# A change to a kernel

A Trainium2 kernel in raw Bass. Each change is traced through the code before it is run; then its result is given, and at the end why.

## The inputs

The reference program's inputs, by name, type and shape:

~~~text
x: float32 [2, 512, 512]
ctx_1024: float32 [2, 8192, 512]
mask_SxS2_bk0: bool [512, 8192]
L0_xattn_Wq: float32 [512, 512]
L0_xattn_bq: float32 [512]
L0_xattn_Wk: float32 [512, 512]
L0_xattn_bk: float32 [512]
L0_xattn_Wv: float32 [512, 512]
L0_xattn_bv: float32 [512]
L0_attn_W_dq: float32 [512, 128]
L0_attn_W_uq: float32 [128, 512]
L0_attn_W_dkv: float32 [512, 128]
L0_attn_W_uk: float32 [128, 512]
L0_attn_W_uv: float32 [128, 512]
L0_attn_W_o: float32 [512, 512]
L0_ffn_sim_matrix: float32 [512, 16]
L0_ffn_gates: float32 [16]
L0_ffn_q_proj: float32 [16, 512, 128]
L0_ffn_k_proj: float32 [16, 512, 128]
L0_ffn_v_proj: float32 [16, 512, 128]
L0_ffn_o_proj: float32 [16, 128, 512]
~~~

## The kernel

This version passes the check below. Parts that the changes do not touch are left out, as marked.

~~~python
from contextlib import ExitStack
import concourse.bass as bass
from concourse import mybir
F32 = mybir.dt.float32
F32R = mybir.dt.float32r
I32 = mybir.dt.int32
U8 = mybir.dt.uint8
ALU = mybir.AluOpType
ACT = mybir.ActivationFunctionType
AX = mybir.AxisListType
P = 128
B, S, D = 2, 512, 512
KEYS = 8192
NT = B * S // P
QT = S // P
DC = D // P
# ... lines 17 to 19 left out
NH, DK = 16, 32
DCQ = 128
E, H = 16, 128
EPS = 1e-5
BIG = 1e30
LOWEST = -3e38
# ... lines 26 to 29 left out
    def sb(self, name, shape, dt=F32):
        return self.ctx.enter_context(self.nc.sbuf_tensor(name, shape, dt))
    def sem(self, name):
        return self.ctx.enter_context(self.nc.semaphore(name))
def chained(eng, sem):
    count = [0]
    def link(ins):
        count[0] += 1
        ins.then_inc(sem, 1)
        eng.wait_ge(sem, count[0])
    return link
def apart(eng, waited):
    eng.sem_inc(waited, 1)
def layernorm_stats(dve, link, x, stats, mv, varp, rows_ready=None):
# ... lines 44 to 48 left out
        ins = dve.bn_aggr(mv[:, t, :], stats[:, t, :])
    link(ins)
    return dve.tensor_scalar(varp[:], mv[:, :, 1], EPS, None, ALU.add)
def queries(nc, T, io):
    with ExitStack() as ctx:
        m = Mem(nc, ctx)
        ps, x, ident = T["ps"], T["x"], T["ident"]
        wThi, wTlo = T["ghi"], T["glo"]
        xn = T["acc"]
        mask = m.sb("mask_rows", [P, 2, KEYS], U8)
        wraw, wvraw = m.sb("wraw", [P, 2, DC, D]), m.sb("wv_raw", [P, DC, D])
        Mhi, Mlo = m.sb("M_hi", [P, DC, D], F32R), m.sb("M_lo", [P, DC, D], F32R)
        xnThi, xnTlo = m.sb("xnT_hi", [P, DC, B * S], F32R), m.sb("xnT_lo", [P, DC, B * S], F32R)
        brows, dot, colsum = m.sb("bias_rows", [P, 2, D]), m.sb("dot", [P, D]), m.sb("colsum", [P, 2 * DC])
        wgcol, bb = m.sb("g_bias", [P, DC]), m.sb("bb", [P, 1])
        chl = m.sb("wqbk_halves", [P, DC, 2], F32R)
        cpair, csum = m.sb("c_pair", [P, NT, 2]), m.sb("c_sum", [P, NT])
        stats, mv = m.sb("stats", [P, NT, 6]), m.sb("mv", [P, NT, 2])
        varp, std, rstd = (m.sb(n, [P, NT]) for n in ("varp", "std", "rstd"))
        red, act_f = m.sb("red", [P, QT, NB]), m.sb("act_f", [P, NB])
# ... lines 69 to 75 stand in the diff
        mask_in = [m.sem("mask_in0"), m.sem("mask_in1")]
        ones_set, ident_set = m.sem("ones_set"), m.sem("ident_set")
        pool_step, dve_step = m.sem("a_pool_step"), m.sem("a_dve_step")
        var_ready, std_ready, xn_ready = m.sem("var_ready"), m.sem("std_ready"), m.sem("xn_ready")
# ... lines 80 to 86 left out
        with nc.Block() as block:
            @block.sync
            def _(sp):
                sp.dma_start(wraw[:, 0], io["Wq"].rearrange("(c p) e -> p c e", p=P)).then_inc(w_in[0], 16)
                sp.dma_start(x[:], io["x"].rearrange("b (t p) d -> p (b t) d", p=P)).then_inc(x_in, 16)
                sp.dma_start(wraw[:, 1], io["Wk"].rearrange("(c p) e -> p c e", p=P)).then_inc(w_in[1], 16)
                for i, n in enumerate(("bq", "bk")):
                    sp.dma_start(brows[:, i], io[n].rearrange("(a d) -> a d", a=1).to_broadcast([P, D])).then_inc(b_in, 16)
                sp.dma_start(bv[:], io["bv"].rearrange("(a d) -> a d", a=1).to_broadcast([P, D])).then_inc(bv_in, 16)
# ... lines 96 to 106 left out
            def _(pool):
                link = chained(pool, pool_step)
                link(pool.memset(ident[:], 0.0))
                pool.affine_select(out=ident[:], in_=ident[:], compare_op=ALU.not_equal, fill=1.0, base=0,
                                   pattern=[[-1, P]], channel_multiplier=1).then_inc(ident_set, 1)
                link(pool.memset(lower[:], 0.0))
                link(pool.affine_select(out=lower[:], in_=lower[:], compare_op=ALU.is_ge, fill=1.0, base=0,
# ... lines 114 to 125 stand in the diff
                pool.wait_ge(wv_in, 16)
                link(pool.tensor_copy(T["Wvhi"][:], wvraw[:]))
                pool.tensor_tensor(T["Wvlo"][:], wvraw[:], T["Wvhi"][:].bitcast(F32), ALU.subtract).then_inc(pool_step, 1)
            @block.scalar
            def _(act):
                def weights_hi(i):
                    act.wait_ge(w_turned, i + 1)
                    act.copy(wThi[:, i // 2, (i % 2) * 512:(i % 2) * 512 + 512], ps[:, i % 2]).then_inc(w_hi, 1)
# ... lines 134 to 139 left out
                for i in range(DC):
                    act.wait_ge(m_ready, i + 1)
                    act.activation(Mhi[:, i], ps[:, 2 + i % 2], ACT.Copy, scale=XSCALE).then_inc(m_hi, 1)
                    for t in (2 * i, 2 * i + 1):
                        act.wait_ge(x_turned, t + 1)
                        act.copy(xnThi[:, :, t * P:(t + 1) * P], ps[:, t % 2].rearrange("p (c r) -> p c r", c=DC)).then_inc(x_hi, 1)
                act.wait_ge(bias_ready, 1)
                for i in range(2 * DC):
                    half, j = divmod(i, DC)
                    act.wait_ge(g_ready, i + 1)
                    act.activation(T["ghi"][:, j, half * 512:half * 512 + 512], ps[:, 5 + i % 2], ACT.Identity,
                                   bias=wgcol[:, j:j + 1], scale=1.0).then_inc(g_hi, 1)
            @block.vector
            def _(dve):
                link = chained(dve, dve_step)
                link(dve.memset(T["ones"][:], 1.0))
                def weights_lo(i):
                    dve.wait_ge(w_hi, i + 1)
                    at = slice((i % 2) * 512, (i % 2) * 512 + 512)
# ... lines 159 to 175 left out
                def dots(which):
                    for j in range(DC):
                        link(dve.tensor_tensor_reduce(out=dot[:], in0=wraw[:, 1 - which, j], in1=brows[:, which], scale=1.0,
                                                      scalar=0.0, op0=ALU.mult, op1=ALU.add,
                                                      accum_out=colsum[:, which * DC + j:which * DC + j + 1]))
# ... lines 181 to 183 left out
                for i in range(DC):
# ... lines 185 to 187 left out
                    for t in (2 * i, 2 * i + 1):
                        dve.wait_ge(x_hi, t + 1)
                        at = slice(t * P, (t + 1) * P)
# ... lines 191 to 291 left out
def cross_attention(nc, T, io):
    with ExitStack() as ctx:
        m = Mem(nc, ctx)
        ps, ident, ghi, glo, live = T["ps"], T["ident"], T["ghi"], T["glo"], T["live"]
# ... lines 296 to 303 left out
        p = m.sb("probs", [P, 2, KB])
        pThi = m.sb("probsT_hi", [P, 2, KB], F32R)
        pTlo = m.sb("probsT_lo", [P, 2, KB], F32R)
        rmax, mnew, nb, dm = (m.sb(n, [P, NT]) for n in ("rmax", "mnew", "nb", "dm"))
# ... lines 308 to 316 left out
        p_ready, corr_ready = m.sem("p_ready"), m.sem("corr_ready")
        pt_ready, pthi_ready, ptlo_ready = m.sem("pt_ready"), m.sem("pt_hi_ready"), m.sem("pt_lo_ready")
        pv_ready, acc_done, l_done = m.sem("pv_ready"), m.sem("acc_done"), m.sem("l_done")
        SCORE, PT, PV, TURN = 0, 2, 4, 6
# ... lines 321 to 335 left out
        with nc.Block() as block:
# ... lines 337 to 343 left out
                def load(r):
                    b = sp.value_load(live[0:1, bass.ds(r, 1)], min_val=0, max_val=NB - 1)
                    first = isinstance(r, int)
                    for s in range(B):
                        if not first:
                            sp.wait_ge(turned[s], r * DC + DC)
                            apart(sp, T["waited"])
                            sp.wait_ge(split[s], r * 2 + 2)
                            apart(sp, T["waited"])
                        sp.dma_start(raw[:, s], context[s, b]).then_inc(ctx_in[s], 16)
                        if s == 0:
                            if not first:
                                sp.wait_ge(bias_ready, r + 1)
                                apart(sp, T["waited"])
                            sp.dma_start(mask[:], masks[b]).then_inc(mblk_in, 16)
# ... lines 359 to 417 left out
                def value(r, u):
                    s = u // QT
                    if u % QT == 0:
                        pe.wait_ge(split[s], r * 2 + 2)
                    pe.wait_ge(ptlo_ready, r * NT + u + 1)
                    pe.wait_ge(acc_done, r * NT + u - 1)
                    n = 0
                    for k in range(KC):
                        for a, b in ((pThi, chi), (pTlo, chi), (pThi, clo)):
                            ins = pe.matmul(ps[:, PV + u % 2], a[:, u % 2, k * P:(k + 1) * P], b[:, s, k],
                                            start=n == 0, stop=n == 3 * KC - 1)
                            n += 1
                    ins.then_inc(pv_ready, 1)
# ... lines 431 to 454 left out
                def probs(r, u):
                    act.wait_ge(nb_ready, r * 2 * NT + 2 * u + 2)
                    if u == 0:
                        act.wait_ge(acc_done, r * NT)
                        act.wait_ge(l_done, r * NT)
                    act.activation(p[:, u % 2], p[:, u % 2], ACT.Exp, bias=nb[:, u:u + 1], scale=1.0,
                                   accum_out=rsum[:, u:u + 1]).then_inc(p_ready, 1)
                    act.activation(corr[:, u:u + 1], dm[:, u:u + 1], ACT.Exp).then_inc(corr_ready, 1)
# ... lines 463 to 478 left out
            def _(dve):
# ... lines 480 to 491 left out
                def row_max(r, u):
                    if u == 0:
                        dve.wait_ge(bias_ready, r + 1)
                        dve.wait_ge(corr_ready, r * NT)
                    dve.wait_ge(score_ready, r * NT + u + 1)
                    dve.wait_ge(pt_ready, r * NT + u - 1)
                    apart(dve, T["waited"])
                    dve.tensor_tensor_reduce(out=p[:, u % 2], in0=ps[:, SCORE + u % 2], in1=bias[:, u % QT],
                                             scale=1.0, scalar=LOWEST, op0=ALU.add, op1=ALU.max,
                                             accum_out=rmax[:, u:u + 1]).then_inc(score_read, 1)
                    dve.wait_ge(score_read, r * NT + u + 1)
                    dve.scalar_tensor_tensor(out=mnew[:, u:u + 1], in0=rmax[:, u:u + 1], scalar=c[:, u:u + 1],
                                             in1=m_run[:, u:u + 1], op0=ALU.add, op1=ALU.max).then_inc(m_step, 1)
                    dve.wait_ge(m_step, r * 2 * NT + 2 * u + 1)
                    dve.tensor_tensor(nb[:, u:u + 1], c[:, u:u + 1], mnew[:, u:u + 1], ALU.subtract).then_inc(nb_ready, 1)
                    dve.tensor_tensor(dm[:, u:u + 1], m_run[:, u:u + 1], mnew[:, u:u + 1],
                                      ALU.subtract).then_inc(nb_ready, 1)
                    dve.wait_ge(nb_ready, r * 2 * NT + 2 * u + 2)
                    dve.tensor_copy(m_run[:, u:u + 1], mnew[:, u:u + 1]).then_inc(m_step, 1)
                def probs_lo(r, u):
                    dve.wait_ge(pthi_ready, r * NT + u + 1)
                    dve.tensor_tensor(pTlo[:, u % 2], ps[:, PT + u % 2], pThi[:, u % 2].bitcast(F32),
                                      ALU.subtract).then_inc(ptlo_ready, 1)
                def accumulate(r, u):
                    dve.wait_ge(corr_ready, r * NT + u + 1)
                    dve.wait_ge(p_ready, r * NT + u + 1)
                    dve.scalar_tensor_tensor(out=l_run[:, u:u + 1], in0=l_run[:, u:u + 1], scalar=corr[:, u:u + 1],
                                             in1=rsum[:, u:u + 1], op0=ALU.mult, op1=ALU.add).then_inc(l_done, 1)
                    dve.wait_ge(pv_ready, r * NT + u + 1)
                    dve.scalar_tensor_tensor(out=acc[:, u], in0=acc[:, u], scalar=corr[:, u:u + 1],
                                             in1=ps[:, PV + u % 2], op0=ALU.mult, op1=ALU.add).then_inc(acc_done, 1)
# ... lines 523 to 534 left out
                for g in range(DC):
                    context_lo(1, 0, g)
                taken(dve, step)
def latents(nc, T, io):
# ... lines 539 to 545 stand in the diff
        wlo = [m.sb(f"W_{n}_lo", [P, D], F32R) for n in ("uq", "uk", "uv")]
        seen, lsum, linv, scale = (m.sb(n, [P, NT]) for n in ("seen", "lsum", "linv", "scale"))
        stats, mv = m.sb("stats2", [P, NT, 6]), m.sb("mv2", [P, NT, 2])
# ... lines 549 to 561 left out
        with nc.Block() as block:
            @block.gpsimd
            def _(pool):
                pool.wait_ge(T["weights_in"], T["weights_total"])
                for n, w in enumerate(("uq", "uk", "uv")):
                    pool.tensor_copy(whi[n][:], T[w][:]).then_inc(w_split, 1)
                    pool.wait_ge(w_split, 2 * n + 1)
                    pool.tensor_tensor(wlo[n][:], T[w][:], whi[n][:].bitcast(F32), ALU.subtract).then_inc(w_split, 1)
            @block.scalar
            def _(act):
                def acc_hi(t):
# ... lines 573 to 575 left out
                    act.copy(aThi[:, t % 2], ps[:, t % 2].rearrange("p (c r) -> p c r", c=DC)).then_inc(a_hi, 1)
# ... lines 577 to 587 left out
                for i in range(4):
                    half, which = divmod(i, 2)
# ... lines 590 to 599 left out
            def _(dve):
# ... lines 601 to 627 left out
                for i in range(4):
                    half, which = divmod(i, 2)
                    at = slice(half * 512, half * 512 + 512)
# ... lines 631 to 633 left out
                for n, (which, c, half) in enumerate(GROUPS):
                    at = slice(half * 512, half * 512 + 512)
                    dve.wait_ge(qk_hi, n + 1)
                    dve.tensor_tensor(T["qkT"][which][1][:, c, at], ps[:, n % 4], T["qkT"][which][0][:, c, at].bitcast(F32),
                                      ALU.subtract).then_inc(qk_lo, 1)
            @block.tensor
            def _(pe):
# ... lines 641 to 672 left out
                for i in range(4):
                    half, which = divmod(i, 2)
                    pe.wait_ge(x_copied, (half + 1) * QT)
                    if i >= 2:
                        pe.wait_ge(llo_ready, i - 1)
                    for d in range(DC):
                        at = slice(d * B * S + half * 512, d * B * S + half * 512 + 512)
# ... lines 680 to 684 left out
                for n, (which, c, half) in enumerate(GROUPS):
                    pe.wait_ge(llo_ready, 2 * half + which + 1)
                    if n >= 4:
                        pe.wait_ge(qk_lo, n - 3)
                    for k, (a, b) in enumerate(halves):
                        ins = pe.matmul(ps[:, n % 4], (whi, wlo)[a][which][:, c * P:(c + 1) * P],
                                        l[b][:, which, half * 512:half * 512 + 512], start=k == 0, stop=k == 2)
                    ins.then_inc(qk_ready, 1)
                    if n % 2:
                        t = n // 2
                        pe.wait_ge(llo_ready, 2 + 2 * (t // QT))
                        if t >= 2:
                            pe.wait_ge(val_copied, t - 1)
                        for k, (a, b) in enumerate(halves):
                            ins = pe.matmul(ps[:, 4 + t % 2], l[a][:, 1, t * P:(t + 1) * P], (whi, wlo)[b][2][:],
                                            start=k == 0, stop=k == 2)
# ... lines 701 to 934 stand in the diff
        m = Mem(nc, ctx)
        ps, x, ident, w, y = T["ps"], T["x"], T["ident"], T["w"], T["y"]
        oT = T["acc"][:].rearrange("p t d -> p (t d)").rearrange("p (c r) -> p c r", c=DC)
        inv, chunked = m.sb("sums_inv", [P, P]), m.sb("sums_inv_chunked", [P, DC, P])
        chunkh = [m.sb(f"sums_inv_{h}", [P, DC, P], F32R) for h in ("hi", "lo")]
        RING = 3
        oThi, oTlo = m.sb("oT_hi", [P, RING, DC, P], F32R), m.sb("oT_lo", [P, RING, DC, P], F32R)
        stats, mv = m.sb("stats3", [P, NT, 6]), m.sb("mv3", [P, NT, 2])
        varp, std, rstd = (m.sb(n, [P, NT]) for n in ("varp3", "std3", "rstd3"))
        xn = m.sb("xn3", [P, 2, D])
# ... lines 945 to 953 left out
        L, L2, key, sel1, sel2, put, on, g, ex = (m.sb(n, [P, NT, E]) for n in (
            "logits", "logits2", "key", "sel1", "sel2", "put", "on", "gated", "gate_exp"))
# ... lines 956 to 969 left out
        TURN, LOGITS, COLSQ, SPREAD, OUT = 0, 2, 3, 4, 6
# ... lines 971 to 973 left out
        def rows(a):
            return a[:].unsqueeze(2).to_broadcast([P, NT, E])
        def cols(a):
            return a[:].unsqueeze(1).to_broadcast([P, NT, E])
        with nc.Block() as block:
            @block.sync
            def _(sp):
# ... lines 981 to 994 left out
            def _(pool):
# ... lines 996 to 1170 left out
                def output(t):
                    pe.wait_ge(o_lo, t + 1)
                    if t >= 2:
                        pe.wait_ge(x_ready, t - 1)
                    o, wo, n = (oThi, oTlo), (T["Wohi"], T["Wolo"]), 0
                    for d in range(DC):
                        for a, b in halves:
                            ins = pe.matmul(ps[:, OUT + t % 2], o[a][:, t % RING, d], wo[b][:, d], start=n == 0,
                                            stop=n == 3 * DC - 1)
                            n += 1
                    ins.then_inc(out_ready, 1)
# ... lines 1182 to 1232 left out
def expert_attention(nc, T, io, out):
    SC = float(H) ** -0.5
# ... lines 1235 to 1237 left out
    with ExitStack() as ctx:
        m = Mem(nc, ctx)
        ps, x, ident, w, y = T["ps"], T["x"], T["ident"], T["w"], T["y"]
        qkT = m.sb("qkT", [P, 2, B * S])
        p, pT = m.sb("y_probs", [P, 2, S]), m.sb("y_probsT", [P, 2, S])
        rmax, nb, rsum, rinv = (m.sb("y_" + n, [P, NT]) for n in ("max", "nb", "sum", "inv"))
# ... lines 1244 to 1248 left out
        s_ready, r_ready, nb_ready, p_ready = m.sem("ys_ready"), m.sem("yr_ready"), m.sem("ynb_ready"), m.sem("yp_ready")
        pt_ready, pt_copied, pv_ready, o_ready = m.sem("ypt_ready"), m.sem("ypt_copied"), m.sem("ypv_ready"), m.sem("yo_ready")
        o_turned, o_hi, o_lo = m.sem("yo_turned"), m.sem("yo_hi"), m.sem("yo_lo")
        unit_ready, added, set_aside, aside_added = (m.sem(n) for n in ("unit_ready", "unit_added", "set_aside", "aside_added"))
        x_ready, stored = m.sem("x3_ready"), m.sem("stored")
        SCORE, TURN, PT, PV, UNIT = 0, 2, 3, 4, 5
        UNITS = [(2 * pair + i, e) for pair in range(NT // 2) for e in range(E) for i in range(2)]
# ... lines 1256 to 1267 left out
        with nc.Block() as block:
# ... lines 1269 to 1318 left out
                def unit(n):
                    t, e = UNITS[n]
                    if e == 0:
                        pe.wait_ge(o_lo, t + 1)
                        pe.wait_ge(qk_copied, 2 * B)
                    if n >= 3:
                        if by_act[n - 3]:
                            pe.wait_ge(set_aside, acts[n - 3])
                        else:
                            pe.wait_ge(added, dves[n - 3])
                    for i, (a, b) in enumerate(((ohi, T["ohi"]), (olo, T["ohi"]), (ohi, T["olo"]))):
                        ins = pe.matmul(ps[:, UNIT + n % 3], a[:, t], b[:, e], start=i == 0, stop=i == 2)
                    ins.then_inc(unit_ready, 1)
                schedule(round_, unit)
            @block.scalar
            def _(act):
# ... lines 1335 to 1357 left out
                def unit(n):
                    t, e = UNITS[n]
                    if by_act[n]:
                        act.wait_ge(unit_ready, n + 1)
                        if t >= 2 and e == 1:
                            act.wait_ge(aside_added, (t - 1) * (NA - 1))
                        act.activation(aside[:, t % 2, e // ASIDE], ps[:, UNIT + n % 3], ACT.Copy,
                                       scale=w[:, t, e:e + 1]).then_inc(set_aside, 1)
                schedule(round_, unit)
            @block.gpsimd
            def _(pool):
                def unit(n):
                    t, e = UNITS[n]
                    if by_act[n] and e >= ASIDE:
                        k, i = e // ASIDE, t % 2
                        pool.wait_ge(set_aside, acts[n])
                        if k == 1:
                            if t >= 2:
                                pool.wait_ge(x_ready, t - 1)
                            pool.tensor_tensor(aside_sum[:, i], aside[:, i, 0], aside[:, i, 1], ALU.add).then_inc(aside_added, 1)
                        else:
                            pool.wait_ge(aside_added, (t - i) * (NA - 1) + 2 * (k - 2) + i + 1)
                            pool.tensor_tensor(aside_sum[:, i], aside_sum[:, i], aside[:, i, k], ALU.add).then_inc(aside_added, 1)
                schedule(lambda i, part: None, unit)
            @block.vector
            def _(dve):
                last_add = {}
                def round_(i, part):
# ... lines 1386 to 1397 left out
                    if part == 3 and i >= 3:
                        u = i - 3
                        dve.wait_ge(o_hi, u + 1)
                        dve.tensor_tensor(olo[:, u], ps[:, TURN, 0:P], ohi[:, u].bitcast(F32), ALU.subtract).then_inc(o_lo, 1)
                def other_experts(t):
                    dve.wait_ge(added, last_add[t])
                    dve.wait_ge(aside_added, (t - t % 2) * (NA - 1) + 2 * (NA - 2) + t % 2 + 1)
                    dve.tensor_tensor(x[:, t], x[:, t], aside_sum[:, t % 2], ALU.add).then_inc(x_ready, 1)
                def unit(n):
                    t, e = UNITS[n]
                    if not by_act[n]:
                        dve.wait_ge(unit_ready, n + 1)
                        if e > 0:
                            dve.wait_ge(added, last_add[t])
                        dve.scalar_tensor_tensor(out=x[:, t], in0=ps[:, UNIT + n % 3], scalar=w[:, t, e:e + 1], in1=x[:, t],
                                                 op0=ALU.mult, op1=ALU.add).then_inc(added, 1)
                        last_add[t] = dves[n]
                    if e == 3 and t % 2 and t >= 3:
                        other_experts(t - 3)
                        other_experts(t - 2)
# ... lines 1418 to 1420 left out
def program(nc, io, out):
    with ExitStack() as ctx:
        m = Mem(nc, ctx)
        T = {"ps": ctx.enter_context(nc.psum_tensor("ps", [P, 8, 512], F32))}
        T["x"] = m.sb("x", [P, NT, D])
        T["ident"] = m.sb("ident", [P, P])
        T["ones"] = m.sb("ones", [P, P])
        T["waited"] = m.sem("waited")
        T["weights_in"], T["weights_total"] = m.sem("weights_in"), 5 * 16
        T["acc"] = m.sb("acc", [P, NT, D])
        T["Wvhi"], T["Wvlo"] = m.sb("Wv_hi", [P, DC, D], F32R), m.sb("Wv_lo", [P, DC, D], F32R)
        T["Wohi"], T["Wolo"] = T["Wvhi"], T["Wvlo"]
# ... lines 1433 to 1439 stand in the diff
            T["uq"], T["uk"], T["uv"] = (latent_weights[:, 2 + i] for i in range(3))
            with ExitStack() as front:
                m = Mem(nc, front)
                T["ghi"], T["glo"] = m.sb("g_hi", [P, DC, B * S], F32R), m.sb("g_lo", [P, DC, B * S], F32R)
                T["c"] = m.sb("c", [P, NT])
                T["live"] = m.sb("live", [P, NB + 2], I32)
# ... lines 1446 to 1455 stand in the diff
            T["xnhi"], T["xnlo"] = m.sb("xn3T_hi", [P, DC, B * S], F32R), m.sb("xn3T_lo", [P, DC, B * S], F32R)
            T["ohi"], T["olo"] = m.sb("O_hi", [P, E, D], F32R), m.sb("O_lo", [P, E, D], F32R)
            T["w"], T["y"] = m.sb("w", [P, NT, E]), T["acc"][:, :, 0:3 * H]
            experts(nc, T, io)
            expert_attention(nc, T, io, out)
_INS = {"x": "x", "ctx": "ctx_1024", "mask": "mask_SxS2_bk0", "Wq": "L0_xattn_Wq", "bq": "L0_xattn_bq",
        "Wk": "L0_xattn_Wk", "bk": "L0_xattn_bk", "Wv": "L0_xattn_Wv", "bv": "L0_xattn_bv", "dq": "L0_attn_W_dq",
        "uq": "L0_attn_W_uq", "dkv": "L0_attn_W_dkv", "uk": "L0_attn_W_uk", "uv": "L0_attn_W_uv", "Wo": "L0_attn_W_o",
# ... lines 1464 to 1481 left out
~~~

## The check

Each version is built for the chip and then run in the instruction-level simulator with its race detector on. The run must end, and the outputs must be finite and agree with the reference within bounds. A version can fail by a data race, a semaphore race, a deadlock, NaN or inf, wrong values, a read of memory that it has not written, or a refusal by the build. The simulator fills memory that was never written with NaN and refuses most reads of bytes that still belong to an earlier tile. The race detector takes semaphore waits and drains, with what follows from them, as order. Queue order serves between TensorE's matmuls and transposes, except in the row-tile case below; on another engine it does not order a compute instruction's write after an earlier compute instruction's read, whatever the distance. It also counts as data races, when nothing orders them, two engines on one PSUM bank and 32-partition quadrant, reads included; two matmuls from different row tiles of one tiling mode into one bank and quadrant; and two Pool instructions in which different Q7 cores both read or both write the same 16 partitions, the cores being counted from each operand's start partition. A wait on an engine's compute instruction covers its earlier compute instructions. Most reads of SBUF or PSUM bytes last written under another tensor's name are refused, padding included.

## Change 1, to the kernel above

~~~diff
--- before.py
+++ after.py
@@ -69,7 +69,6 @@
         lower, grid = m.sb("lower", [P, NB, NB]), m.sb("grid", [P, NB, NB])
         iota_i, iota, rank, number = m.sb("iota_i", [P, NB], I32), m.sb("iota", [P, NB]), m.sb("rank", [P, NB]), m.sb("number", [P, NB])
         order, total = m.sb("order", [P, NB]), m.sb("total", [P, 1])
-        closed = m.sb("closed_raw", [P, 2, P])
         bv, bv_in = m.sb("bv_rows", [P, D]), m.sem("bv_in")
         x_in, b_in, wv_in = m.sem("x_in"), m.sem("b_in"), m.sem("wv_in")
         w_in = [m.sem("wq_in"), m.sem("wk_in")]
@@ -114,12 +113,6 @@
                                         pattern=[[-1, NB], [1, NB]], channel_multiplier=0))
                 link(pool.iota(iota_i[:], pattern=[[1, NB]], base=0, channel_multiplier=0))
                 pool.tensor_copy(iota[:], iota_i[:]).then_inc(ones_set, 1)
-                link(pool.memset(closed[:], 0.0))
-                for i, sign in enumerate((1, -1)):
-                    link(pool.affine_select(out=closed[:, i], in_=closed[:, i], compare_op=ALU.is_ge, fill=-BIG, base=0,
-                                            pattern=[[sign, P]], channel_multiplier=-sign))
-                link(pool.tensor_copy(T["closed"][:], closed[:]))
-                link(pool.tensor_copy(T["ident_r"][:], ident[:]))
                 pool.wait_ge(xn_ready, NT)
                 pool.wait_ge(bv_in, 16)
                 link(pool.tensor_tensor(x[:], x[:], bv[:].unsqueeze(1).to_broadcast([P, NT, D]), ALU.add))
@@ -539,7 +532,7 @@
     with ExitStack() as ctx:
         m = Mem(nc, ctx)
         ps, x, ident, acc = T["ps"], T["x"], T["ident"], T["acc"]
-        xn, xnT = T["o"], T["v"]
+        xn, xnT = m.sb("xn2", [P, NT, D]), T["v"]
         aThi, aTlo = m.sb("accT_hi", [P, 2, DC, P], F32R), m.sb("accT_lo", [P, 2, DC, P], F32R)
         lhi, llo = m.sb("lat_hi", [P, 2, B * S], F32R), m.sb("lat_lo", [P, 2, B * S], F32R)
         whi = [m.sb(f"W_{n}_hi", [P, D], F32R) for n in ("uq", "uk", "uv")]
@@ -701,234 +694,241 @@
                         ins.then_inc(val_ready, 1)
 def heads(nc, T, io):
     HC = P // DK
-    STEPS = NH // HC
     SC = float(DK) ** -0.5
     AHEAD = 2
     UNITS = [(b, g) for b in range(B) for g in range(3)]
-    TILES = ((0,), (1,), (2, 3))
+    PARTS = (((0, 0, 0),), ((1, 512, 0),), ((3, 896, 0), (2, 1024, P)))
+    SPAN = ((0, 512), (512, 384), (896, 384))
+    COLUMN = {kt: at for part in PARTS for kt, at, _ in part}
     NU = len(UNITS)
+    RING = 3
+    PAIRS = NH // 2
     LOADS = 6 * 16
     with ExitStack() as ctx:
         m = Mem(nc, ctx)
         ps, ident = T["ps"], T["ident"]
         q3 = [m.sb(f"q3_{j}", [3 * DK + 2, B * S], F32R) for j in range(HC)]
         k3 = [m.sb(f"k3_{j}", [3 * DK + 2, B * S], F32R) for j in range(HC)]
-        closed_r, ident_r = T["closed"], T["ident_r"]
-        pT = [[m.sb(f"head_probsT{b}{g}", [P, (512, 384, 384)[g]]) for g in range(3)] for b in range(B)]
+        pT = [m.sb(f"head_probsT{i}", [P, B, 1280])[:] for i in range(RING - 1)]
+        pT.append(T["latent"][:].rearrange("p a d -> p (a d)").rearrange("p (b n) -> p b n", b=B))
         rmax = m.sb("head_max", [P, 2, NT])
+        tri, closed_r, ident_r = m.sb("tri", [P, S]), m.sb("closed", [P, P], F32R), m.sb("ident_twice", [P, 2, P], F32R)
         mrow = [[m.sb(f"max_row_{h}{j}", [NT, P], F32R) for h in ("hi", "lo")] for j in range(2)]
-        vh = m.sb("head_v", [P, 2, NT, DK + 1])
+        hb = m.sb("head_sum_rows", [P, 2, S])
         wraw, same = T["Wo"], m.sb("same", [P, HC * NT])
         oT = T["acc"][:].rearrange("p t d -> p (t d)").rearrange("p (c r) -> p c r", c=DC)
-        sums_of = T["o"][:].rearrange("p t d -> p (t d)").rearrange("p (c r) -> p c r", c=DC)
-        pool_step, const_set, wo_in = m.sem("d_pool_step"), m.sem("head_consts"), m.sem("wo_in")
-        ones_set, sums_in = m.sem("k_ones_set"), m.sem("sums_in")
+        pool_step, tri_set, wo_in, wo_split = m.sem("d_pool_step"), m.sem("tri_set"), m.sem("wo_in"), m.sem("wo_split")
+        ones_set, sums_in = m.sem("k_ones_set"), [m.sem("sums_in0"), m.sem("sums_in1")]
         qk_in = [m.sem(f"qk_in{j}") for j in range(HC)]
         max_in = [m.sem(f"max_in{j}") for j in range(HC)]
-        row_ready, row_read, max_turned, max_split = (m.sem(n) for n in ("row_ready", "row_read", "max_turned", "max_split"))
-        unit_ready, p_ready, v_set = m.sem("unit_ready"), m.sem("hp_ready"), m.sem("head_v_set")
-        pv_ready, o_copied, l_read = m.sem("hpv_ready"), m.sem("ho_copied"), m.sem("hl_read")
+        row_ready, row_read, max_turned = m.sem("row_ready"), m.sem("row_read"), m.sem("max_turned")
+        max_hi, max_lo = m.sem("max_hi"), m.sem("max_lo")
+        unit_ready, p_ready = m.sem("unit_ready"), m.sem("hp_ready")
+        pv_ready, o_copied, l_copied = m.sem("hpv_ready"), m.sem("ho_copied"), m.sem("hl_copied")
         ROW, UNIT, TURN, PV = 0, 2, 5, 6
-        def chunk(r, k):
-            return bass.ds(r + (k // HC - 1), 1)
-        def steps(eng, body):
-            with eng.Fori(1, STEPS) as r:
-                body(r, 2 * HC)
-            body(STEPS, HC)
         with nc.Block() as block:
             @block.sync
             def _(sp):
                 order = ((0, 0, 1), (0, 1, 0))
-                def load(r, k):
-                    j = k % HC
-                    sp.wait_ge(unit_ready, r * (HC * NU) + (k - HC + 1) * NU)
-                    apart(sp, T["waited"])
+                def load(h):
+                    c, j = divmod(h, HC)
+                    if h >= HC:
+                        sp.wait_ge(unit_ready, (h - HC + 1) * NU)
                     for which in range(2):
                         for i in range(3):
-                            src = T["qkT"][which][order[which][i]][j * DK:(j + 1) * DK, chunk(r, k)]
+                            src = T["qkT"][which][order[which][i]][j * DK:(j + 1) * DK, c]
                             sp.dma_start((q3, k3)[which][j][i * DK:(i + 1) * DK].bitcast(F32),
-                                         src.rearrange("p a b -> p (a b)").bitcast(F32)).then_inc(qk_in[j], 16)
-                def max_rows(r, k):
-                    j = k % HC
-                    sp.wait_ge(max_split, r * (2 * HC) + 2 * (k + 1))
-                    apart(sp, T["waited"])
-                    for h in range(2):
-                        sp.dma_start(q3[j][3 * DK + h:3 * DK + h + 1].bitcast(F32), mrow[k % 2][h][:].bitcast(F32)).then_inc(max_in[j], 16)
-                for k in range(AHEAD + 1):
-                    load(1, k)
+                                         src.bitcast(F32)).then_inc(qk_in[j], 16)
+                def max_rows(h):
+                    j = h % HC
+                    sp.wait_ge(max_lo, h + 1)
+                    for i in range(2):
+                        sp.dma_start(q3[j][3 * DK + i:3 * DK + i + 1].bitcast(F32),
+                                     mrow[h % 2][i][:].bitcast(F32)).then_inc(max_in[j], 16)
+                load(0)
                 sp.dma_start(wraw[:], io["Wo"].rearrange("(c p) e -> p c e", p=P)).then_inc(wo_in, 16)
-                for k in range(AHEAD):
-                    max_rows(1, k)
-                def body(r, last):
-                    for k in range(HC):
-                        if k + AHEAD + 1 < last:
-                            load(r, k + AHEAD + 1)
-                        if k + AHEAD < last:
-                            max_rows(r, k + AHEAD)
-                steps(sp, body)
-                for c in range(STEPS):
-                    for k in range(HC):
-                        sp.wait_ge(l_read, (c + 1) * (B * HC) + (k + 1) * B)
-                        at = c * HC * NT + k * NT
-                        sp.dma_start(T["sums"][at:at + NT], sums_of[k * DK:k * DK + 1, c]).then_inc(sums_in, 16)
-                sp.wait_ge(sums_in, 16 * NH)
+                load(1)
+                load(2)
+                max_rows(0)
+                for k in range(NH):
+                    if k + 1 < NH:
+                        max_rows(k + 1)
+                    if k + AHEAD + 1 < NH:
+                        load(k + AHEAD + 1)
             @block.gpsimd
             def _(pool):
                 link = chained(pool, pool_step)
-                pool.sem_inc(v_set, HC)
-                pool.memset(vh[:, :, :, DK:DK + 1], 1.0).then_inc(const_set, 1)
-                def value(r, k):
-                    pool.wait_ge(pv_ready, r * (HC * NU) + (k - 1) * NU)
-                    apart(pool, T["waited"])
-                    at = r * P + (k * DK - P)
-                    pool.tensor_copy(vh[:, k % 2, :, 0:DK], T["v"][:, :, bass.ds(at, DK)]).then_inc(v_set, 1)
-                for k in range(AHEAD):
-                    value(1, k)
-                pool.wait_ge(v_set, HC + AHEAD)
+                link(pool.memset(tri[:], 0.0))
+                pool.affine_select(out=tri[:, S - P:S], in_=tri[:, S - P:S], compare_op=ALU.is_ge, fill=-BIG, base=0,
+                                   pattern=[[-1, P]], channel_multiplier=1).then_inc(tri_set, 1)
+                pool.wait_ge(tri_set, 1)
+                pool.tensor_copy(closed_r[:], tri[:, S - P:S]).then_inc(tri_set, 1)
+                pool.tensor_copy(ident_r[:], ident[:].unsqueeze(1).to_broadcast([P, 2, P])).then_inc(tri_set, 1)
                 pool.wait_ge(wo_in, 16)
                 link(pool.tensor_copy(T["Wohi"][:], wraw[:]))
-                link(pool.tensor_tensor(T["Wolo"][:], wraw[:], T["Wohi"][:].bitcast(F32), ALU.subtract))
+                pool.tensor_tensor(T["Wolo"][:], wraw[:], T["Wohi"][:].bitcast(F32), ALU.subtract).then_inc(wo_split, 1)
                 link(pool.tensor_copy(same[:], ident[:, 0:HC * NT]))
-                for c in range(1, STEPS):
+                for c in range(1, NH // HC):
                     link(pool.tensor_tensor(same[:], same[:], ident[:, c * HC * NT:(c + 1) * HC * NT], ALU.add))
                 link(pool.tensor_copy(T["place"][:].rearrange("p t (k e) -> p t k e", e=DK),
                                       same[:].rearrange("p (k t) -> p t k", t=NT).unsqueeze(3).to_broadcast([P, NT, HC, DK])))
-                def body(r, last):
-                    for k in range(HC):
-                        if k + AHEAD < last:
-                            value(r, k + AHEAD)
-                steps(pool, body)
+                def sums(pair, b):
+                    s = pair * B + b
+                    pool.wait_ge(l_copied, s + 1)
+                    for i in range(2):
+                        h = 2 * pair + i
+                        row = (2 - 2 * (pair % 2) + i) * DK
+                        at = h * NT + b * QT
+                        pool.dma_start(T["sums"][at:at + QT], hb[row:row + 1, s % 2]).then_inc(sums_in[s % 2], 16)
+                for s in range(PAIRS * B):
+                    sums(s // B, s % B)
+                for half in sums_in:
+                    pool.wait_ge(half, 16 * NH * B // 2)
             @block.tensor
             def _(pe):
-                pe.sem_inc(row_ready, HC * NT)
-                pe.sem_inc(max_turned, HC)
-                pe.sem_inc(unit_ready, HC * NU)
-                pe.sem_inc(pv_ready, HC * NU)
-                def row(r, k, t):
-                    j, b, q = k % HC, t // QT, t % QT
+                def row(h, t):
+                    j, b, q = h % HC, t // QT, t % QT
+                    n = h * NT + t
                     if t == 0:
-                        pe.wait_ge(qk_in[j], r * LOADS + (k // HC) * LOADS)
-                    pe.wait_ge(row_read, r * (HC * NT) + (k * NT + t - 1))
-                    bank = ps[:, ROW + t % 2]
-                    pe.matmul(bank[:, 0:(q + 1) * P], q3[j][0:3 * DK, t * P:(t + 1) * P],
-                              k3[j][0:3 * DK, b * S:b * S + (q + 1) * P], start=True, stop=False)
-                    pe.matmul(bank[:, q * P:(q + 1) * P], closed_r[:, 0], ident_r[:], start=False,
-                              stop=True).then_inc(row_ready, 1)
-                def turn_max(r, k):
-                    pe.wait_ge(row_read, r * (HC * NT) + (k + 1) * NT)
-                    pe.wait_ge(max_split, r * (2 * HC) + 2 * k)
-                    pe.transpose(ps[0:NT, TURN, 0:P], rmax[:, k % 2], ident[:]).then_inc(max_turned, 1)
-                def unit(r, k, v):
-                    k, v = k + v // NU, v % NU
-                    j, (b, g) = k % HC, UNITS[v]
+                        pe.wait_ge(qk_in[j], (h // HC + 1) * LOADS)
+                    if n >= 2:
+                        pe.wait_ge(row_read, n - 1)
+                    pe.matmul(ps[:, ROW + t % 2, 0:(q + 1) * P], q3[j][0:3 * DK, t * P:(t + 1) * P],
+                              k3[j][0:3 * DK, b * S:b * S + (q + 1) * P], start=True, stop=True).then_inc(row_ready, 1)
+                def turn_max(h):
+                    pe.wait_ge(row_read, (h + 1) * NT)
+                    if h >= 1:
+                        pe.wait_ge(max_lo, h)
+                    pe.transpose(ps[0:NT, TURN, 0:P], rmax[:, h % 2], ident[:]).then_inc(max_turned, 1)
+                def unit(h, v):
+                    j, (b, g) = h % HC, UNITS[v]
                     if v == 0:
-                        pe.wait_ge(max_in[j], r * 32 + (k // HC) * 32)
-                    pe.wait_ge(p_ready, r * (HC * NU) + (k * NU + v - 2))
-                    col = 0
-                    for kt in TILES[g]:
-                        n, k0 = S - kt * P, b * S + kt * P
-                        pe.matmul(ps[:, UNIT + g, col:col + n], k3[j][:, k0:k0 + P], q3[j][:, k0:k0 + n], start=True, stop=False)
-                        ins = pe.matmul(ps[:, UNIT + g, col:col + P], closed_r[:, 1], ident_r[:], start=False, stop=True)
-                        col += n
-                    ins.then_inc(unit_ready, 1)
-                def value(r, k, v):
-                    b, g = UNITS[v]
-                    pe.wait_ge(p_ready, r * (HC * NU) + (k * NU + v + 1))
-                    if g == 0:
-                        if b == 0:
-                            pe.wait_ge(v_set, r * HC + (k + 1))
-                        pe.wait_ge(o_copied, r * (B * HC) + (k - 1) * B + b + 1)
-                        pe.wait_ge(l_read, r * (B * HC) + (k - 1) * B + b + 1)
-                    col = 0
-                    for kt in TILES[g]:
-                        n = S - kt * P
-                        ins = pe.matmul(ps[0:DK + 1, PV + b, kt * P:S], vh[:, k % 2, b * QT + kt], pT[b][g][:, col:col + n],
-                                        start=kt == 0, stop=kt == QT - 1)
-                        col += n
-                    ins.then_inc(pv_ready, 1)
-                for k in range(AHEAD):
-                    for t in range(NT):
-                        row(1, k, t)
-                    turn_max(1, k)
+                        pe.wait_ge(max_in[j], (h // HC + 1) * 32)
+                    n = h * NU + v
+                    if n >= 3:
+                        pe.wait_ge(p_ready, n - 2)
+                    for kt, _, col in PARTS[g]:
+                        w, k0 = S - kt * P, b * S + kt * P
+                        pe.matmul(ps[:, UNIT + g, col:col + w], k3[j][:, k0:k0 + P], q3[j][:, k0:k0 + w],
+                                  start=col == 0, stop=False, skip_group_check=True)
+                    n = len(PARTS[g])
+                    pe.matmul(ps[:, UNIT + g, 0:n * P], closed_r[:], ident_r[:, 0:n].rearrange("p n q -> p (n q)"), start=False,
+                              stop=True, skip_group_check=True).then_inc(unit_ready, 1)
+                def value(pair, b, tiles):
+                    s = pair * B + b
+                    if 0 in tiles:
+                        pe.wait_ge(p_ready, (2 * pair + 1) * NU + (b + 1) * 3)
+                        if s >= 2:
+                            pe.wait_ge(o_copied, s - 1)
+                            pe.wait_ge(l_copied, s - 1)
+                    v0, l0 = 2 * (pair % 2), 2 - 2 * (pair % 2)
+                    for kt in tiles:
+                        w, at = S - kt * P, COLUMN[kt]
+                        for quarter, i, ones in ((v0, 0, 0), (v0 + 1, 1, 0), (l0, 0, 1), (l0 + 1, 1, 1)):
+                            h = 2 * pair + i
+                            lhsT = T["ones"][:, 0:DK] if ones else T["v"][:, b * QT + kt, h * DK:(h + 1) * DK]
+                            ins = pe.matmul(ps[quarter * DK:(quarter + 1) * DK, PV + s % 2, kt * P:S], lhsT,
+                                            pT[h % RING][:, b, at:at + w], start=kt == 0, stop=kt == QT - 1)
+                    if QT - 1 in tiles:
+                        ins.then_inc(pv_ready, 1)
+                for t in range(NT):
+                    row(0, t)
+                row(1, 0)
+                row(1, 1)
+                turn_max(0)
+                for t in range(2, NT):
+                    row(1, t)
                 pe.wait_ge(ones_set, HC)
-                pe.wait_ge(const_set, 1)
-                unit(1, 0, 0)
-                unit(1, 0, 1)
-                def body(r, last):
-                    for k in range(HC):
-                        for v in range(NU):
-                            if k < HC - 1 or v + 2 < NU or last > HC:
-                                unit(r, k, v + 2)
-                            if k + AHEAD < last:
-                                for t in ((0, 1), (2, 3), (4, 5), (6,), (7,), ())[v]:
-                                    row(r, k + AHEAD, t)
-                            value(r, k, v)
-                        if k + AHEAD < last:
-                            turn_max(r, k + AHEAD)
-                steps(pe, body)
+                pe.wait_ge(tri_set, 3)
+                for k in range(NH + 2):
+                    def rows(*ts):
+                        if k + AHEAD < NH:
+                            for t in ts:
+                                row(k + AHEAD, t)
+                    def units(*vs):
+                        if k < NH:
+                            for v in vs:
+                                unit(k, v)
+                    def values(*tiles):
+                        if k >= 2:
+                            value((k - 2) // 2, k % 2, tiles)
+                    rows(0, 1)
+                    if k + 1 < NH:
+                        turn_max(k + 1)
+                    units(0)
+                    rows(2)
+                    units(1)
+                    values(0, 1)
+                    rows(3)
+                    units(2)
+                    rows(4)
+                    units(3)
+                    values(2, 3)
+                    rows(5)
+                    units(4)
+                    rows(6, 7)
+                    units(5)
             @block.scalar
             def _(act):
-                act.sem_inc(p_ready, HC * NU)
-                act.sem_inc(o_copied, HC * B)
-                def probs(r, k, v):
-                    k, v = k + v // NU, v % NU
+                def max_high(h):
+                    act.wait_ge(max_turned, h + 1)
+                    if h >= 2:
+                        act.wait_ge(max_in[(h - 2) % HC], ((h - 2) // HC + 1) * 32)
+                    act.activation(mrow[h % 2][0][:], ps[0:NT, TURN, 0:P], ACT.Copy, scale=-1.0).then_inc(max_hi, 1)
+                def probs(h, v):
                     b, g = UNITS[v]
-                    n = sum(S - kt * P for kt in TILES[g])
-                    act.wait_ge(unit_ready, r * (HC * NU) + (k * NU + v + 1))
-                    act.wait_ge(pv_ready, r * (HC * NU) + ((k - 1) * NU + v + 1))
-                    act.activation(pT[b][g][:, 0:n], ps[:, UNIT + g, 0:n], ACT.Exp, scale=SC).then_inc(p_ready, 1)
-                def output(r, k, b):
-                    act.wait_ge(pv_ready, r * (HC * NU) + (k * NU + (b + 1) * 3))
-                    rows = slice(k * DK, (k + 1) * DK)
-                    act.copy(oT[rows, chunk(r, k), b * S:(b + 1) * S], ps[0:DK, PV + b].unsqueeze(1)).then_inc(o_copied, 1)
+                    at, n = SPAN[g]
+                    act.wait_ge(unit_ready, h * NU + v + 1)
+                    if h >= RING:
+                        act.wait_ge(pv_ready, (h - RING) // 2 * B + b + 1)
+                    if h == RING - 1:
+                        act.wait_ge(wo_split, 1)
+                    act.activation(pT[h % RING][:, b, at:at + n], ps[:, UNIT + g, 0:n], ACT.Exp, scale=SC).then_inc(p_ready, 1)
+                def output(pair, b):
+                    s = pair * B + b
+                    v0, l0 = 2 * (pair % 2) * DK, (2 - 2 * (pair % 2)) * DK
+                    act.wait_ge(pv_ready, s + 1)
+                    act.copy(oT[v0:v0 + 2 * DK, pair // 2, b * S:(b + 1) * S], ps[v0:v0 + 2 * DK, PV + s % 2]).then_inc(o_copied, 1)
+                    if s >= 2:
+                        act.wait_ge(sums_in[s % 2], 32 * (s // 2))
+                    act.copy(hb[l0:l0 + 2 * DK, s % 2], ps[l0:l0 + 2 * DK, PV + s % 2]).then_inc(l_copied, 1)
                 for j in range(HC):
                     act.copy(k3[j][3 * DK:3 * DK + 2].rearrange("a (t p) -> a t p", p=P),
                              T["ones"][3 * DK:3 * DK + 2].unsqueeze(1).to_broadcast([2, NT, P])).then_inc(ones_set, 1)
-                probs(1, 0, 0)
-                probs(1, 0, 1)
-                def body(r, last):
-                    for k in range(HC):
-                        for v in range(NU):
-                            if k < HC - 1 or v + 2 < NU or last > HC:
-                                probs(r, k, v + 2)
-                            if v == 3:
-                                output(r, k, 0)
-                        output(r, k, 1)
-                steps(act, body)
+                max_high(0)
+                for k in range(NH + 2):
+                    if k + 1 < NH:
+                        max_high(k + 1)
+                    for v in range(NU if k < NH else 0):
+                        probs(k, v)
+                        if v == 4 and k >= 2:
+                            output((k - 2) // 2, k % 2)
+                    if k >= NH:
+                        output((k - 2) // 2, k % 2)
             @block.vector
             def _(dve):
-                dve.sem_inc(row_read, HC * NT)
-                dve.sem_inc(max_split, 2 * HC)
-                dve.sem_inc(l_read, HC * B)
-                def row_max(r, k, t):
+                def row_max(h, t):
                     n = (t % QT + 1) * P
-                    dve.wait_ge(row_ready, r * (HC * NT) + (k * NT + t + 1))
-                    dve.tensor_reduce(rmax[:, k % 2, t:t + 1], ps[:, ROW + t % 2, 0:n], AX.X, ALU.max).then_inc(row_read, 1)
-                def split_max(r, k):
-                    dve.wait_ge(max_turned, r * HC + (k + 1))
-                    dve.tensor_scalar(mrow[k % 2][0][:], ps[0:NT, TURN, 0:P], -1.0, None, ALU.mult).then_inc(max_split, 1)
-                    dve.wait_ge(max_split, r * (2 * HC) + 2 * k + 1)
-                    dve.scalar_tensor_tensor(out=mrow[k % 2][1][:], in0=ps[0:NT, TURN, 0:P], scalar=-1.0,
-                                             in1=mrow[k % 2][0][:].bitcast(F32), op0=ALU.mult, op1=ALU.subtract).then_inc(max_split, 1)
-                def sums(r, k, b):
-                    dve.wait_ge(pv_ready, r * (HC * NU) + (k * NU + (b + 1) * 3))
-                    dve.tensor_copy(sums_of[k * DK:k * DK + 1, chunk(r, k), b * S:(b + 1) * S],
-                                    ps[DK:DK + 1, PV + b].unsqueeze(1)).then_inc(l_read, 1)
-                for k in range(AHEAD):
-                    for t in range(NT):
-                        row_max(1, k, t)
-                    split_max(1, k)
-                def body(r, last):
-                    for k in range(HC):
-                        for t in range(NT):
-                            if k + AHEAD < last:
-                                row_max(r, k + AHEAD, t)
-                            if t == 5:
-                                sums(r, k, 0)
-                        sums(r, k, 1)
-                        if k + AHEAD < last:
-                            split_max(r, k + AHEAD)
-                steps(dve, body)
+                    if t == 0 and h >= 2:
+                        dve.wait_ge(max_turned, h - 1)
+                    dve.wait_ge(row_ready, h * NT + t + 1)
+                    dve.tensor_tensor_reduce(out=ps[:, ROW + t % 2, 0:n], in0=ps[:, ROW + t % 2, 0:n], in1=tri[:, S - n:S],
+                                             scale=1.0, scalar=LOWEST, op0=ALU.add, op1=ALU.max,
+                                             accum_out=rmax[:, h % 2, t:t + 1]).then_inc(row_read, 1)
+                def max_low(h):
+                    dve.wait_ge(max_hi, h + 1)
+                    dve.scalar_tensor_tensor(out=mrow[h % 2][1][:], in0=ps[0:NT, TURN, 0:P], scalar=-1.0,
+                                             in1=mrow[h % 2][0][:].bitcast(F32), op0=ALU.mult, op1=ALU.subtract).then_inc(max_lo, 1)
+                dve.wait_ge(tri_set, 1)
+                for t in range(NT):
+                    row_max(0, t)
+                for h in range(1, NH):
+                    row_max(h, 0)
+                    row_max(h, 1)
+                    max_low(h - 1)
+                    for t in range(2, NT):
+                        row_max(h, t)
+                max_low(NH - 1)
 def experts(nc, T, io):
     Q3 = 3 * H
     with ExitStack() as ctx:
@@ -1433,7 +1433,6 @@
         T["sums"], T["place"] = m.sb("head_sums", [P, P]), m.sb("place", [P, NT, P], F32R)
         with ExitStack() as early:
             m = Mem(nc, early)
-            T["closed"], T["ident_r"] = m.sb("closed", [P, 2, P], F32R), m.sb("ident_r", [P, P], F32R)
             T["m_run"], T["l_run"] = m.sb("m_run", [P, NT]), m.sb("l_run", [P, NT])
             latent_weights = m.sb("latent_weights", [P, 5, D])
             T["dqkv"] = latent_weights[:, 0:2].rearrange("p i (c e) -> p i c e", e=DCQ)
@@ -1446,10 +1445,10 @@
                 queries(nc, T, io)
                 cross_attention(nc, T, io)
             m = Mem(nc, early)
-            T["v"], T["o"] = m.sb("v", [P, NT, D]), m.sb("o", [P, NT, D])
+            T["v"] = m.sb("v", [P, NT, D])
             T["qkT"] = [[m.sb(f"{n}T_{h}", [P, DC, B * S], F32R) for h in ("hi", "lo")] for n in ("q", "k")]
             latents(nc, T, io)
-            T["Wo"] = latent_weights[:, 0:DC]
+            T["Wo"], T["latent"] = latent_weights[:, 0:DC], latent_weights
             heads(nc, T, io)
         with ExitStack() as late:
             m = Mem(nc, late)
~~~

### Trace

1. Hunks in order.
- queries: drops `closed_raw` and the Pool links filling `T["closed"]` and `T["ident_r"]`.
- latents: `xn` moves from `T["o"]` to its own `xn2`.
- heads: head loop unrolled. `pT` is a ring of three, the third on `latent_weights`. New `tri`, `closed_r`, `ident_r`, `hb`. Row masks move to DVE, max high half to ACT, values go by head pairs into four quadrants of banks 6 and 7. Sums leave by Pool DMAs, and semaphore counts start at zero.
- program: `closed`, `ident_r`, `o` go; `T["latent"]` comes.

2. Are removed names still read? `T["o"]` was `xn` in latents and `sums_of` in heads; both are replaced. `T["closed"]` and `T["ident_r"]` were read in heads, now local. In queries each removed `link` carried its own wait and `chained` counts itself. The neighbours are the `iota` copy and the add on `x`, which share no bytes. Whether a left-out line waits on `a_pool_step` by number is not printed.

3. Space. `xn2` is 16 KiB where `o` was 16 KiB. Heads gain about 10 (pT), 3.5 (tri, closed, ident) and 4 (hb) KiB and lose 16 (o), 2 (vh) and 1.5 KiB. This is about a 2 KiB decrease.

4. Masks. `affine_select` on `tri[:, S-P:S]` keeps p - col >= 0, so -BIG stands where key > query with queries on partitions. For t=1, n=256, `tri[:, S - n:S]` is 128 zeros and the triangle: the diagonal block is last, as required. For units, out[m, n] = closed_r[n, m], -BIG where key m > query n. That is right too. For g=2, kt=3 lands in columns 0:128 and kt=2 in 128:384, both with the diagonal first, so the mask over 0:256 fits. `start=col==0` clears the bank's bits once; kt=2 finds its bits clear and overwrites, then the mask adds. The Trainium skill's PSUM page gives exactly this idiom.

5. Who writes the constants? The memset is linked, the select raises `tri_set` to 1, Pool waits for it, and two copies make 3. DVE waits 1 and PE waits 3. No other increment can meet the DVE wait, since the later ones follow Pool's own wait.

6. Row banks. row n waits `row_read` n-1, which is row n-2 reduced; `tensor_tensor_reduce` writes in place into PSUM in fp32, with one PSUM input. `rmax[:, h % 2]` is rewritten at t=0 after `max_turned` h-1, i.e. transpose h-2. Head 2 waits 1. Closed.

7. Max rows. ACT `max_high(h)` waits `max_turned` h+1 and, from h=2, `max_in` of h-2; that DMA followed `max_lo`, so both halves of `mrow` are free. DVE `max_low` waits `max_hi`, so ACT and DVE never share bank 5 at once. `turn_max(h)` waits `max_lo` h. The DMA into q3 rows 96 and 97 for h=4 follows `max_lo` 5, hence transpose 4 on PE at k=3, hence units of head 0. Ordered.

8. Loads. load(4) waits `unit_ready` 6; the row matmuls of head 0 precede those units. `qk_in[j]` gets 96 per load, waited at 96, 192, and so on. A second load cannot start before PE passed the first wait.

9. Does the ring of pT hold? Head h=3 writes `pT[0]`: b=0 waits `pv_ready` 1, b=1 waits 2. Those are pair 0, b 0 and 1, and head 0 is in pair 0. h=4: (1)//2=0, waits 1 and 2, head 1. h=5: 3 and 4, head 2 in pair 1. h=15: (12)//2=6, 13 and 14, head 12. All right. Column coverage is 0:512, 512:896, 896:1280, and `COLUMN` is 0, 512, 1024, 896 for kt 0 to 3.

10. Could the ring deadlock? At k=3 ACT `probs(3, 3)` waits `pv_ready` 2. PE issues unit(3,3), then `values(2, 3)` of pair 0, b=1, before units(4). Its first part needed `p_ready` 12, from head 1. unit(3,3) needs `p_ready` 19, given by probs(3,0), which needs only `pv_ready` 1 from k=2. rows(3) and rows(4) at k=3 need `row_read` of head 5; DVE's `max_low(4)` between them needs `max_high(4)`, the first thing ACT does at k=3, after turn_max(4). That follows only rows 0 and 1 on PE. No cycle appears. Prologue: row(1,2) waits `row_read` 9, and max_low(0) needs transpose 0, issued before it.

11. The alias on latent weights. 5*512 = 2560 = 2*1280. The first write is at h=2 and waits `wo_split` 1, raised by the `Wolo` subtract; the `Wohi` copy before it was waited on. No later reader of `wraw` exists in heads, and the latents block closed before the Wo DMA.

12. Values. Outputs start at partitions 0, 32, 64 and 96 with M=32, legal column tiles per the skill's TensorE page. The four groups share a bank but sit in different quadrants, whose bits are independent; contraction is 128 for all, so no row tile differs. kt=0 starts over 0:512, later ones add. s=2 waits `o_copied` and `l_copied` 1. pair 1 has v0=2, l0=0: heads 6 mod 4 style placement gives head 2 at partitions 64, chunk `pair // 2` = 0, as oT wants. No `skip_group_check` is given here, but each quadrant has a single open group.

13. Tail. k=16 and 17 issue pair 7, with `p_ready` 93 and 96; ACT does output(7,0), output(7,1). SP max_rows(15) at k=14 needs max_lo 16, from transpose 15 at PE k=14.

14. Sums. Two Pool DMAs per s raise `sums_in[s % 2]` by 32; ACT s=2 waits 32*1 before writing `hb`. Final 16*16*2/2=256 = 8*32. Rows h*8+b*4, four each, fill all 128. The source row 2-2*(pair%2)+i times 32 matches the ones quarter.

15. Weighing: no fault is found. The riskiest new access is ACT's write into `pT[h % RING]`, including the Wo bytes, closed by `act.wait_ge(pv_ready, (h - RING) // 2 * B + b + 1)` and the `wo_split` wait. What remains open is a builder objection to interleaved quadrant groups. The forecast is a pass.

Verdict before the run: it passes the check (chance of passing: 86 in 100).

### Result

The version passed the check. It also gave the right result on a Trainium2 chip.

## Why change 1 passed

A near version failed with a semaphore race:

~~~text
SemaphoreRace: Activation (I-3712) waits for semaphore $182 sums_in >= 32, which can be met by Pool (I-2604) (incremented it to 16), Pool (I-2605) (incremented it to 32) and also by Pool (I-2607) (incremented it to 48), Pool (I-2608) (incremented it to 64): on hardware the wait may pass after either.
~~~

From that version to this one:

~~~diff
--- before.py
+++ after.py
@@ -719,5 +719,5 @@
         oT = T["acc"][:].rearrange("p t d -> p (t d)").rearrange("p (c r) -> p c r", c=DC)
         pool_step, tri_set, wo_in, wo_split = m.sem("d_pool_step"), m.sem("tri_set"), m.sem("wo_in"), m.sem("wo_split")
-        ones_set, sums_in = m.sem("k_ones_set"), m.sem("sums_in")
+        ones_set, sums_in = m.sem("k_ones_set"), [m.sem("sums_in0"), m.sem("sums_in1")]
         qk_in = [m.sem(f"qk_in{j}") for j in range(HC)]
         max_in = [m.sem(f"max_in{j}") for j in range(HC)]
@@ -780,8 +780,9 @@
                         row = (2 - 2 * (pair % 2) + i) * DK
                         at = h * NT + b * QT
-                        pool.dma_start(T["sums"][at:at + QT], hb[row:row + 1, s % 2]).then_inc(sums_in, 16)
+                        pool.dma_start(T["sums"][at:at + QT], hb[row:row + 1, s % 2]).then_inc(sums_in[s % 2], 16)
                 for s in range(PAIRS * B):
                     sums(s // B, s % B)
-                pool.wait_ge(sums_in, 16 * NH * B)
+                for half in sums_in:
+                    pool.wait_ge(half, 16 * NH * B // 2)
             @block.tensor
             def _(pe):
@@ -890,5 +891,5 @@
                     act.copy(oT[v0:v0 + 2 * DK, pair // 2, b * S:(b + 1) * S], ps[v0:v0 + 2 * DK, PV + s % 2]).then_inc(o_copied, 1)
                     if s >= 2:
-                        act.wait_ge(sums_in, 32 * (s - 1))
+                        act.wait_ge(sums_in[s % 2], 32 * (s // 2))
                     act.copy(hb[l0:l0 + 2 * DK, s % 2], ps[l0:l0 + 2 * DK, PV + s % 2]).then_inc(l_copied, 1)
                 for j in range(HC):
~~~

The easiest place to break is the reuse of `hb[..., s % 2]`. Here ACT writes a half only after it has waited for both Pool DMAs for s-2. Pool issues DMAs for s after `pool.wait_ge(l_copied, s + 1)`, and does not wait for those of s-1 to land.

The near version had one `sums_in` and waited `32 * (s - 1)`. At s=2 that is 32. By then the copy for s=1 may have released two more DMAs. The message shows this: I-2604 and I-2605 reach 32, and I-2607 and I-2608 could also meet the wait. These are likely the pairs for s=0 and s=1. The skill's DMA page gives the rule: each engine's share completes separately, so DMAs in flight on one semaphore can fill each other's count; use one semaphore per in-flight slot.

Here `.then_inc(sums_in[s % 2], 16)` and `act.wait_ge(sums_in[s % 2], 32 * (s // 2))` keep the parities apart. At s=2 only s=0 has raised semaphore 0, giving 32. At s=3, s=1 gives 32; at s=15, seven earlier odd steps give 224. The DMAs for s cannot add early, since they wait for `l_copied`, raised by the copy behind this very wait. The last wait on each half is 16*16*2//2 = 256, which is all eight pairs.

The trace in hindsight. The forecast was right, but by an incomplete route: no step asked which DMAs could meet the `sums_in` wait. Step 14 recounts it correctly ("ACT s=2 waits 32*1", final 256) without saying why two semaphores are needed, and step 15 ranks the `pT` write as riskiest. Steps 9 to 11 close that ring soundly: head 15 waits 13 and 14, for head 12.



Step 2 leaves open a numbered wait on `a_pool_step` in left-out lines; the pass shows no failure there. The pass also settles step 15's doubt about a builder objection to interleaved quadrant groups: none was raised. The chip result was right too.

To carry over. When a change sends DMAs from a double-buffered tile, check for each reuse wait which other DMAs may be in flight on the same semaphore, not only that the count is right; where an increment that the wait does not count is ordered neither after the wait nor after the increments it counts, give each slot its own semaphore.
